# A change to a kernel

A Trainium2 kernel in Tile for eight cores. Each change is traced through the code before it is run; then its result is given, and at the end why.

## The inputs

From the reference program:

~~~python
kernel_name = 'mk_macaron_d1_jaxref_r8_043eac'
_drawn_inputs = setup_float32
def setup_float32(seed: int=0):
    np.random.seed(seed)
    _w = jnp.asarray
    def _L0_attn_setup():
        import jax, jax.numpy as jnp
        import numpy as np
        from jax import lax
        N_EMBD = 128
        N_HEAD = 16
        HEAD_DIM = N_EMBD // N_HEAD
        EPS = 1e-06
        B, T = (4, 256)
        def _feature_map(x):
            return jax.nn.elu(x) + 1.0
        key = jax.random.key(0)
        ks = jax.random.split(key, 5)
        scale = 1.0 / np.sqrt(N_EMBD)
        return {'x': jax.random.normal(ks[0], (B, T, N_EMBD), jnp.float32), 'W_attn': jax.random.normal(ks[1], (N_EMBD, 3 * N_EMBD), jnp.float32) * scale, 'b_attn': jax.random.normal(ks[2], (3 * N_EMBD,), jnp.float32) * 0.01, 'W_proj': jax.random.normal(ks[3], (N_EMBD, N_EMBD), jnp.float32) * scale, 'b_proj': jax.random.normal(ks[4], (N_EMBD,), jnp.float32) * 0.01}
    _L0_attn_in = _L0_attn_setup()
    def _L0_ffn_setup():
        import jax, jax.numpy as jnp
        import numpy as np
        B, S = (4, 64)
        H = 128
        I = 352
        E = 8
        K = 2
        IS = 176
        key = jax.random.key(0)
        ks = jax.random.split(key, 8)
        def init(k, shape, fan_in):
            return (jax.random.normal(k, shape, jnp.float32) / np.sqrt(fan_in)).astype(jnp.float32)
        return {'hidden_states': jax.random.normal(ks[0], (B, S, H), jnp.float32), 'gate_w': init(ks[1], (H, E), H), 'Wg': init(ks[2], (E, H, I), H), 'Wu': init(ks[3], (E, H, I), H), 'Wd': init(ks[4], (E, I, H), I), 'Sg': init(ks[5], (H, IS), H), 'Su': init(ks[6], (H, IS), H), 'Sd': init(ks[7], (IS, H), IS)}
    _L0_ffn_in = _L0_ffn_setup()
    _d = {'L0_attn_x': _L0_attn_in['x'], 'L0_attn_W_attn': _L0_attn_in['W_attn'], 'L0_attn_b_attn': _L0_attn_in['b_attn'], 'L0_attn_W_proj': _L0_attn_in['W_proj'], 'L0_attn_b_proj': _L0_attn_in['b_proj'], 'L0_ffn_gate_w': _L0_ffn_in['gate_w'], 'L0_ffn_Wg': _L0_ffn_in['Wg'], 'L0_ffn_Wu': _L0_ffn_in['Wu'], 'L0_ffn_Wd': _L0_ffn_in['Wd'], 'L0_ffn_Sg': _L0_ffn_in['Sg'], 'L0_ffn_Su': _L0_ffn_in['Su'], 'L0_ffn_Sd': _L0_ffn_in['Sd']}
    _x0 = _d['L0_attn_x']
    _d['L0_attn_x'] = jax.random.normal(jax.random.fold_in(jax.random.key(0), 1), (32, 256, 128), dtype=_x0.dtype)
    del _x0
    return _d
def setup_float32(seed=0):
    import zlib
    import numpy as np
    out = dict(_drawn_inputs(seed))
    spreads = {}
    factors = {'L0_attn_b_attn': 3.526, 'L0_attn_b_proj': 3.795}
    for name, (base, spread) in spreads.items():
        noise = np.random.default_rng([zlib.crc32(name.encode()), seed]).standard_normal(out[name].shape)
        drawn = base * np.exp(spread * noise) if base else spread * noise
        out[name] = jnp.asarray(drawn.astype(out[name].dtype))
    for name, factor in factors.items():
        out[name] = (out[name] * factor).astype(out[name].dtype)
    return out
def setup_inputs():
    return {k: jnp.asarray(v).astype(jnp.bfloat16) for k, v in setup_float32(0).items()}
~~~

## The kernel

This version passes the check below. Lines that stand in the diff are not repeated here, as marked.

~~~python
from concourse import bass, mybir
F32 = mybir.dt.float32
BF = mybir.dt.bfloat16
ALU = mybir.AluOpType
ACT = mybir.ActivationFunctionType
AX = mybir.AxisListType
def input_shard_spec():
    return {"L0_attn_x": (("core_a", "core_b", "hbm"), None, None)}
def kernel(tc, ins, outs):
    nc = tc.nc
    out = outs[0]
    x_d = ins["L0_attn_x"]
    E, H, I = ins["L0_ffn_Wg"].shape
    IS = ins["L0_ffn_Sg"].shape[1]
    NTOK = x_d.shape[0] * x_d.shape[1]
    NT = NTOK // 128
    NB = NT // 2
    EI = E * I
# ... lines 19 to 87 stand in the diff
        nc.vector.tensor_sub(out=gc[:], in0=gw[:], in1=pgw[:])
        gch = cst.tile([128, E], BF, name="gch")
        nc.vector.tensor_copy(out=gch[:], in_=gc[:])
        gcl = cst.tile([128, E], BF, name="gcl")
        nc.vector.tensor_sub(out=gcl[:], in0=gc[:], in1=gch[:])
        cross = {}
        for t in range(NR):
# ... lines 95 to 106 stand in the diff
            st = wk.tile([128, 2, 6], F32, name="st")
            mv = wk.tile([128, 2, 2], F32, name="mv")
            for i in range(2):
                nc.vector.bn_stats(out=st[:, i, :], in_=src[:, i, :])
            for i in range(2):
                nc.vector.bn_aggr(out=mv[:, i, :], in_=st[:, i, :])
            ve = wk.tile([128, 2], F32, name="ve")
            nc.gpsimd.tensor_scalar_add(out=ve[:], in0=mv[:, :, 1], scalar1=1e-5)
            rs = wk.tile([128, 2], F32, name="rs")
            nc.gpsimd.tensor_tensor(out=rs[:], in0=ve[:], in1=mhalf[:], op=ALU.pow)
            return mv, rs
        def apply_ln(eng, dst, src, mv, rs):
# ... lines 119 to 334 stand in the diff
~~~

## The check

Each version is built for the chip and then run in the instruction-level simulator with its race detector on. The run must end, and the outputs must be finite and agree with the reference within bounds. A version can fail by a data race, a semaphore race, a deadlock, NaN or inf, wrong values, a read of memory that it has not written, or a refusal by the build. The simulator fills memory that was never written with NaN and refuses most reads of bytes that still belong to an earlier tile. Tile gives a tile its slot at its first write; tiles of one tag take their slots in the order in which the code first writes them, while other ready work may be reordered; a deadlock over slots is found when the kernel is built.

## Change 1, to the kernel above

~~~diff
--- before.py
+++ after.py
@@ -19,69 +19,54 @@
     TOT = EI + IS
     NI = (TOT + 127) // 128
     NR = EI // 128
+    PAD = NI * 128
+    NS = NI // 2
     NH, HD = 16, 8
     from contextlib import ExitStack
     with ExitStack() as es:
         cst = es.enter_context(tc.tile_pool(name="cst", bufs=1))
-        wk = es.enter_context(tc.tile_pool(name="wk", bufs=3))
-        hp = es.enter_context(tc.tile_pool(name="hp", bufs=4))
+        wk = es.enter_context(tc.tile_pool(name="wk", bufs=2))
+        xp = es.enter_context(tc.tile_pool(name="xp", bufs=3))
+        hp = es.enter_context(tc.tile_pool(name="hp", bufs=6))
+        sgp = es.enter_context(tc.tile_pool(name="sgp", bufs=14))
         pg = es.enter_context(tc.tile_pool(name="pg", bufs=2, space=bass.MemoryType.PSUM))
         pu = es.enter_context(tc.tile_pool(name="pu", bufs=2, space=bass.MemoryType.PSUM))
         po = es.enter_context(tc.tile_pool(name="po", bufs=1, space=bass.MemoryType.PSUM))
         pm = es.enter_context(tc.tile_pool(name="pm", bufs=3, space=bass.MemoryType.PSUM))
+        dr = es.enter_context(tc.tile_pool(name="dr", bufs=3, space=bass.MemoryType.DRAM))
         xb = cst.tile([128, NT, 128], BF, name="xb")
-        dr = es.enter_context(tc.tile_pool(name="dr", bufs=3, space=bass.MemoryType.DRAM))
         xf = x_d[:, :, :].flatten_outer_dims().rearrange("(t p) h -> p t h", p=128)
-        nc.sync.dma_start(out=xb[:, 0:2, :], in_=xf[:, 0:2, :])
-        Wg = cst.tile([128, TOT], BF, name="Wg")
-        Wu = cst.tile([128, TOT], BF, name="Wu")
+        Wg = cst.tile([128, PAD], BF, name="Wg")
+        Wu = cst.tile([128, PAD], BF, name="Wu")
         Wd = cst.tile([128, NI, 128], BF, name="Wd")
         gw = cst.tile([128, E], BF, name="gw")
         Wa = cst.tile([128, 3 * H], BF, name="Wa")
         Wp = cst.tile([128, H], BF, name="Wp")
-        ba = cst.tile([2, 3 * H], BF, name="ba")
-        bp = cst.tile([1, H], BF, name="bp")
+        ba = cst.tile([128, 3 * H], BF, name="ba")
+        bp = cst.tile([128, H], BF, name="bp")
+        nc.sync.dma_start(out=xb[:, 0:2, :], in_=xf[:, 0:2, :])
+        nc.scalar.dma_start(out=gw[:], in_=ins["L0_ffn_gate_w"][:, :])
+        nc.sync.dma_start(out=xb[:, 2:NT, :], in_=xf[:, 2:NT, :])
         nc.scalar.dma_start(out=Wg[:, 0:EI].rearrange("h (e i) -> h e i", e=E),
                             in_=ins["L0_ffn_Wg"][:, :, :].rearrange("e h i -> h e i"))
-        nc.sync.dma_start(out=gw[:], in_=ins["L0_ffn_gate_w"][:, :])
-        nc.sync.dma_start(out=xb[:, 2:NT, :], in_=xf[:, 2:NT, :])
         nc.sync.dma_start(out=Wu[:, 0:EI].rearrange("h (e i) -> h e i", e=E),
                           in_=ins["L0_ffn_Wu"][:, :, :].rearrange("e h i -> h e i"))
-        nc.scalar.dma_start(out=Wd[:, 0:NR, :],
-                            in_=ins["L0_ffn_Wd"][:, :, :].flatten_outer_dims().rearrange("(t p) h -> p t h", p=128))
         nc.sync.dma_start(out=Wg[:, EI:TOT], in_=ins["L0_ffn_Sg"][:, :])
         nc.sync.dma_start(out=Wu[:, EI:TOT], in_=ins["L0_ffn_Su"][:, :])
-        nc.sync.dma_start(out=Wd[:, NR, :], in_=ins["L0_ffn_Sd"][0:128, :])
-        nc.sync.dma_start(out=Wd[0:IS - 128, NR + 1, :], in_=ins["L0_ffn_Sd"][128:IS, :])
-        nc.sync.dma_start(out=Wa[:], in_=ins["L0_attn_W_attn"][:, :])
-        nc.sync.dma_start(out=Wp[:], in_=ins["L0_attn_W_proj"][:, :])
-        nc.gpsimd.memset(ba[:], 1.0)
-        nc.sync.dma_start(out=ba[0:1, :], in_=ins["L0_attn_b_attn"][:].rearrange("(o f) -> o f", o=1))
-        nc.sync.dma_start(out=bp[:], in_=ins["L0_attn_b_proj"][:].rearrange("(o f) -> o f", o=1))
         ident = cst.tile([128, 128], BF, name="ident")
         nc.gpsimd.memset(ident[:], 1.0)
         nc.gpsimd.affine_select(out=ident[:], in_=ident[:], pattern=[[-1, 128]], compare_op=ALU.is_equal,
                                 fill=0.0, base=0, channel_multiplier=1)
         mhalf = cst.tile([128, 2], F32, name="mhalf")
         nc.gpsimd.memset(mhalf[:], -0.5)
-        tri = cst.tile([128, 128], BF, name="tri")
-        nc.gpsimd.memset(tri[:], 1.0)
-        nc.gpsimd.affine_select(out=tri[:], in_=tri[:], pattern=[[1, 128]], compare_op=ALU.is_ge,
-                                fill=0.0, base=0, channel_multiplier=-1)
-        bd = cst.tile([128, NH], F32, name="bd")
-        nc.gpsimd.memset(bd[:], 1.0)
-        nc.gpsimd.affine_select(out=bd[:], in_=bd[:], pattern=[[-HD, NH]], compare_op=ALU.is_ge,
-                                fill=0.0, base=0, channel_multiplier=1)
-        nc.gpsimd.affine_select(out=bd[:], in_=bd[:], pattern=[[HD, NH]], compare_op=ALU.is_ge,
-                                fill=0.0, base=HD - 1, channel_multiplier=-1)
-        jm = cst.tile([128, 4], F32, name="jm")
-        nc.vector.tensor_reduce(out=jm[:], in_=bd[:].rearrange("p (g j) -> p j g", j=4), op=ALU.add, axis=AX.X)
-        ones = cst.tile([2, 256], BF, name="ones")
-        nc.gpsimd.memset(ones[:], 1.0)
-        mone = cst.tile([128, 1], F32, name="mone")
-        nc.gpsimd.memset(mone[:], -1.0)
         jmat = cst.tile([128, 128], BF, name="jmat")
-        nc.gpsimd.memset(jmat[:], 1.0 / 128)
+        nc.vector.memset(jmat[:], 1.0 / 128)
+        warm = cst.tile([128, 1], F32, name="warm")
+        nc.scalar.activation(out=warm[:], in_=mhalf[:, 0:1], func=ACT.Silu)
+        NCP = 3
+        ccp = [cst.tile([128, 2, 128], BF, name=f"ccp{k}") for k in range(NCP)]
+        for k in range(NCP):
+            nc.vector.memset(ccp[k][:], 0.0)
         pgw = pm.tile([128, E], F32, name="pgw", tag="m")
         nc.tensor.matmul(pgw[:], jmat[:], gw[:], start=True, stop=True)
         gc = cst.tile([128, E], F32, name="gc")
@@ -95,12 +80,47 @@
             e0, e1 = (128 * t) // I, (128 * t + 127) // I
             if e0 != e1:
                 cross[t] = (e0, e1, e1 * I - 128 * t)
+        cidx = {t: k for k, t in enumerate(cross)}
         Wx = cst.tile([128, max(1, len(cross)), 2, 128], BF, name="Wx")
-        nc.gpsimd.memset(Wx[:], 0.0)
-        for k, (t, (e0, e1, sp)) in enumerate(cross.items()):
-            nc.gpsimd.tensor_copy(out=Wx[:, k, 0, 0:sp], in_=Wu[:, 128 * t:128 * t + sp])
-            nc.gpsimd.tensor_copy(out=Wx[:, k, 1, sp:128], in_=Wu[:, 128 * t + sp:128 * t + 128])
-        cidx = {t: k for k, t in enumerate(cross)}
+        bd = cst.tile([128, NH], F32, name="bd")
+        jm = cst.tile([128, 4], F32, name="jm")
+        tri = cst.tile([128, 128], BF, name="tri")
+        ones = cst.tile([128, 256], BF, name="ones")
+        mone = cst.tile([128, 1], F32, name="mone")
+        def late_setup():
+            nc.vector.memset(Wx[:], 0.0)
+            nc.vector.memset(Wg[:, TOT:PAD], 0.0)
+            nc.vector.memset(Wu[:, TOT:PAD], 0.0)
+            nc.vector.memset(Wd[:, NI - 1, :], 0.0)
+            nc.vector.memset(ba[:], 0.0)
+            nc.vector.memset(ba[32:33, 0:2 * H], 1.0)
+            nc.vector.memset(bp[:], 0.0)
+            nc.vector.memset(ones[:], 1.0)
+            nc.vector.memset(mone[:], -1.0)
+            nc.scalar.dma_start(out=Wd[:, 0:NR, :],
+                                in_=ins["L0_ffn_Wd"][:, :, :].flatten_outer_dims().rearrange("(t p) h -> p t h", p=128))
+            nc.sync.dma_start(out=Wd[:, NR, :], in_=ins["L0_ffn_Sd"][0:128, :])
+            nc.sync.dma_start(out=Wd[0:IS - 128, NR + 1, :], in_=ins["L0_ffn_Sd"][128:IS, :])
+            yield
+            for k, (t, (e0, e1, sp)) in enumerate(cross.items()):
+                nc.gpsimd.tensor_copy(out=Wx[:, k, 0, 0:sp], in_=Wu[:, 128 * t:128 * t + sp])
+                nc.gpsimd.tensor_copy(out=Wx[:, k, 1, sp:128], in_=Wu[:, 128 * t + sp:128 * t + 128])
+            yield
+            nc.sync.dma_start(out=Wa[:], in_=ins["L0_attn_W_attn"][:, :])
+            nc.sync.dma_start(out=Wp[:], in_=ins["L0_attn_W_proj"][:, :])
+            nc.sync.dma_start(out=ba[0:1, :], in_=ins["L0_attn_b_attn"][:].rearrange("(o f) -> o f", o=1))
+            nc.sync.dma_start(out=bp[0:1, :], in_=ins["L0_attn_b_proj"][:].rearrange("(o f) -> o f", o=1))
+            nc.gpsimd.memset(tri[:], 1.0)
+            nc.gpsimd.affine_select(out=tri[:], in_=tri[:], pattern=[[1, 128]], compare_op=ALU.is_ge,
+                                    fill=0.0, base=0, channel_multiplier=-1)
+            yield
+            nc.gpsimd.memset(bd[:], 1.0)
+            nc.gpsimd.affine_select(out=bd[:], in_=bd[:], pattern=[[-HD, NH]], compare_op=ALU.is_ge,
+                                    fill=0.0, base=0, channel_multiplier=1)
+            nc.gpsimd.affine_select(out=bd[:], in_=bd[:], pattern=[[HD, NH]], compare_op=ALU.is_ge,
+                                    fill=0.0, base=HD - 1, channel_multiplier=-1)
+            nc.vector.tensor_reduce(out=jm[:], in_=bd[:].rearrange("p (g j) -> p j g", j=4), op=ALU.add, axis=AX.X)
+        X0 = [xb[:, 2 * b:2 * b + 2, :] for b in range(NB)]
         X1 = [cst.tile([128, 2, 128], F32, name=f"x1_{b}") for b in range(NB)]
         X2 = [cst.tile([128, 2, 128], F32, name=f"x2_{b}") for b in range(NB)]
         def stats(src):
@@ -119,216 +139,272 @@
             for i in range(2):
                 eng.tensor_scalar(out=dst[:, i, :], in0=src[:, i, :], scalar1=mv[:, i, 0:1],
                                   scalar2=rs[:, i:i + 1], op0=ALU.subtract, op1=ALU.mult)
-        def prep(src, raw):
+        npre = [0]
+        def prep(src, raw, res, first=False):
             mv, rs = stats(src)
+            yield
             hi = wk.tile([128, 2, 128], BF, name="hi")
-            pt = pm.tile([128, 2, 256], BF, name="pt", tag="m")
-            xT = wk.tile([128, 2, 256], BF, name="xT")
-            pl = pm.tile([128, 2, E], F32, name="pl", tag="m")
+            xT = xp.tile([128, 2, 256], BF, name="xT")
             if raw:
+                pt = pm.tile([128, 2, 256], BF, name="pt", tag="m")
+                for i in range(2):
+                    nc.tensor.transpose(pt[:, 1, 128 * i:128 * i + 128], src[:, i, :], ident[:])
                 apply_ln(nc.vector, hi, src, mv, rs)
-                for i in range(2):
-                    nc.tensor.transpose(pt[:, 1, 128 * i:128 * i + 128], src[:, i, :], ident[:])
+                yield
                 for i in range(2):
                     nc.tensor.transpose(pt[:, 0, 128 * i:128 * i + 128], hi[:, i, :], ident[:])
                 nc.scalar.copy(out=xT[:], in_=pt[:])
+                res["xT"] = xT
+                yield
+                pl = pm.tile([128, 2, E], F32, name="pl", tag="m")
                 for i in range(2):
                     xs = xT[:, 1, 128 * i:128 * i + 128]
                     nc.tensor.matmul(pl[:, i, :], xs, gch[:], start=True, stop=False)
                     nc.tensor.matmul(pl[:, i, :], xs, gcl[:], start=False, stop=True)
             else:
                 xn = wk.tile([128, 2, 128], F32, name="xn")
-                apply_ln(nc.vector, xn, src, mv, rs)
+                apply_ln(nc.gpsimd, xn, src, mv, rs)
+                yield
                 nc.gpsimd.tensor_copy(out=hi[:], in_=xn[:])
                 lo = wk.tile([128, 2, 128], BF, name="lo")
                 nc.gpsimd.tensor_sub(out=lo[:], in0=xn[:], in1=hi[:])
+                yield
+                pt = pm.tile([128, 2, 256], BF, name="pt", tag="m")
                 for i in range(2):
                     nc.tensor.transpose(pt[:, 0, 128 * i:128 * i + 128], hi[:, i, :], ident[:])
                 for i in range(2):
                     nc.tensor.transpose(pt[:, 1, 128 * i:128 * i + 128], lo[:, i, :], ident[:])
                 nc.scalar.copy(out=xT[:], in_=pt[:])
+                res["xT"] = xT
+                yield
+                pl = pm.tile([128, 2, E], F32, name="pl", tag="m")
                 for i in range(2):
                     nc.tensor.matmul(pl[:, i, :], xT[:, 0, 128 * i:128 * i + 128], gw[:], start=True, stop=False)
                     nc.tensor.matmul(pl[:, i, :], xT[:, 1, 128 * i:128 * i + 128], gw[:], start=False, stop=True)
-            lg = wk.tile([128, 2, E], F32, name="lg")
-            if raw:
-                for i in range(2):
-                    nc.vector.tensor_scalar_mul(out=lg[:, i, :], in0=pl[:, i, :], scalar1=rs[:, i:i + 1])
-            else:
-                nc.vector.tensor_copy(out=lg[:], in_=pl[:])
             mx = wk.tile([128, 2, 8], F32, name="mx")
             for i in range(2):
-                nc.vector.max(out=mx[:, i, :], in_=lg[:, i, :])
+                nc.vector.max(out=mx[:, i, :], in_=pl[:, i, :])
             sm = wk.tile([128, 2, 1], F32, name="sm")
             nc.vector.tensor_add(out=sm[:], in0=mx[:, :, 0:1], in1=mx[:, :, 1:2])
             z = wk.tile([128, 2, E], F32, name="z")
-            nc.vector.scalar_tensor_tensor(out=z[:], in0=lg[:], scalar=2.0, in1=sm[:].to_broadcast([128, 2, E]),
-                                           op0=ALU.mult, op1=ALU.subtract)
+            nc.vector.scalar_tensor_tensor(out=z[:], in0=sm[:].to_broadcast([128, 2, E]), scalar=-0.5, in1=pl[:],
+                                           op0=ALU.mult, op1=ALU.add)
+            mk = wk.tile([128, 2, E], F32, name="mk")
+            nc.vector.tensor_tensor(out=mk[:], in0=pl[:], in1=mx[:, :, 1:2].to_broadcast([128, 2, E]), op=ALU.is_ge)
             th = wk.tile([128, 2, E], F32, name="th")
-            nc.scalar.activation(out=th[:], in_=z[:], func=ACT.Tanh, scale=0.5)
-            mk = wk.tile([128, 2, E], F32, name="mk")
-            nc.vector.tensor_tensor(out=mk[:], in0=lg[:], in1=mx[:, :, 1:2].to_broadcast([128, 2, E]), op=ALU.is_ge)
-            cc = wk.tile([128, 2, E], BF, name="cc")
-            nc.vector.scalar_tensor_tensor(out=cc[:], in0=th[:], scalar=1.0, in1=mk[:], op0=ALU.add, op1=ALU.mult)
-            pc = pm.tile([E, 256], BF, name="pc", tag="m")
+            if raw:
+                for i in range(2):
+                    nc.scalar.activation(out=th[:, i, :], in_=z[:, i, :], func=ACT.Tanh, scale=rs[:, i:i + 1])
+            else:
+                nc.scalar.activation(out=th[:], in_=z[:], func=ACT.Tanh)
+            yield
+            cc = ccp[npre[0] % NCP]
+            npre[0] += 1
+            nc.vector.scalar_tensor_tensor(out=cc[:, :, 0:E], in0=th[:], scalar=1.0, in1=mk[:], op0=ALU.add,
+                                           op1=ALU.mult)
+            yield
+            pc = pm.tile([128, 256], BF, name="pc", tag="m")
             for i in range(2):
                 nc.tensor.transpose(pc[:, 128 * i:128 * i + 128], cc[:, i, :], ident[:])
             cT = wk.tile([E, 256], BF, name="cT")
-            nc.scalar.mul(out=cT[:], in_=pc[:], mul=0.5)
+            nc.scalar.mul(out=cT[:], in_=pc[0:E, :], mul=0.5)
             cd = dr.tile([E, 256], BF, name="cd")
             nc.sync.dma_start(out=cd[:], in_=cT[:])
             cb = wk.tile([128, E, 256], BF, name="cb")
             nc.sync.dma_start(out=cb[:], in_=cd[:].partition_broadcast(128))
-            xc = wk.tile([128, E, 256], BF, name="xc")
-            for e0, e1, eng in ((0, 2, nc.vector), (2, 3, nc.gpsimd), (3, 4, nc.gpsimd), (4, 6, nc.vector),
-                                (6, 7, nc.gpsimd), (7, 8, nc.gpsimd)):
-                eng.tensor_tensor(out=xc[:, e0:e1, :], in0=cb[:, e0:e1, :],
-                                  in1=xT[:, 0:1, :].to_broadcast([128, e1 - e0, 256]), op=ALU.mult)
-            return xT, xc
-        def ffn(src, dst, pr):
-            xT, xc = pr
-            acc = po.tile([128, 2, 128], F32, name="acc")
-            for t0 in range(0, NI, 2):
-                g = pg.tile([128, 2, 256], F32, name="g")
-                u = pu.tile([128, 2, 256], F32, name="u")
-                rows = [min(128, TOT - 128 * (t0 + j)) for j in range(2)]
-                for j in range(2):
-                    t, r = t0 + j, rows[j]
-                    nc.tensor.matmul(g[0:r, j, :], Wg[:, 128 * t:128 * t + r], xT[:, 0, :], start=True, stop=True)
-                for j in range(2):
-                    t, r = t0 + j, rows[j]
-                    if t >= NR:
-                        nc.tensor.matmul(u[0:r, j, :], Wu[:, 128 * t:128 * t + r], xT[:, 0, :], start=True, stop=True)
-                    elif t in cross:
-                        e0, e1, sp = cross[t]
-                        nc.tensor.matmul(u[:, j, :], Wx[:, cidx[t], 0, :], xc[:, e0, :], start=True, stop=False)
-                        nc.tensor.matmul(u[:, j, :], Wx[:, cidx[t], 1, :], xc[:, e1, :], start=False, stop=True)
-                    else:
-                        nc.tensor.matmul(u[:, j, :], Wu[:, 128 * t:128 * t + 128], xc[:, (128 * t) // I, :],
-                                         start=True, stop=True)
-                sg = hp.tile([128, 2, 256], BF, name="sg")
-                hh = hp.tile([128, 2, 256], BF, name="hh")
-                if rows[0] == rows[1]:
-                    nc.scalar.activation(out=sg[:], in_=g[:], func=ACT.Silu)
-                    nc.vector.tensor_tensor(out=hh[:], in0=u[:], in1=sg[:], op=ALU.mult)
-                else:
-                    for j in range(2):
-                        r = rows[j]
-                        nc.scalar.activation(out=sg[0:r, j, :], in_=g[0:r, j, :], func=ACT.Silu)
-                        nc.vector.tensor_tensor(out=hh[0:r, j, :], in0=u[0:r, j, :], in1=sg[0:r, j, :], op=ALU.mult)
-                for j in range(2):
-                    t, r = t0 + j, rows[j]
-                    for i in range(2):
-                        nc.tensor.matmul(acc[:, i, :], hh[0:r, j, 128 * i:128 * i + 128], Wd[0:r, t, :],
-                                         start=(t == 0 and i == 0), stop=(t == NI - 1 and i == 1),
-                                         skip_group_check=True)
-            nc.vector.scalar_tensor_tensor(out=dst, in0=acc[:], scalar=0.5, in1=src, op0=ALU.mult, op1=ALU.add)
+            yield
+            xc = xp.tile([128, E, 256], BF, name="xc")
+            res["xc"] = xc
+            for e in range(E):
+                eng = nc.gpsimd
+                if first and e in (0, 1, 3, 5, 6):
+                    eng = nc.vector
+                eng.tensor_tensor(out=xc[:, e, :], in0=cb[:, e, :], in1=xT[:, 0, :], op=ALU.mult)
+                if e % 2 == 1:
+                    yield
         def attn(src, dst):
             mv, rs = stats(src)
+            yield
             hi = wk.tile([128, 2, 128], BF, name="hia")
-            apply_ln(nc.vector, hi, src, mv, rs)
+            apply_ln(nc.gpsimd, hi, src, mv, rs)
+            v1 = wk.tile([128, 2, NH, HD + 1], BF, name="v1")
+            nc.gpsimd.memset(v1[:, :, :, HD:HD + 1], 1.0)
+            yield
             pt = pm.tile([128, 256], BF, name="pta", tag="m")
             for i in range(2):
                 nc.tensor.transpose(pt[:, 128 * i:128 * i + 128], hi[:, i, :], ident[:])
             xT = wk.tile([128, 256], BF, name="xTa")
             nc.scalar.copy(out=xT[:], in_=pt[:])
+            yield
             pqk = pm.tile([128, 2, 256], F32, name="pqk", tag="m")
             for c in range(2):
                 nc.tensor.matmul(pqk[:, c, :], Wa[:, 128 * c:128 * c + 128], xT[:], start=True, stop=False)
                 nc.tensor.matmul(pqk[:, c, :], ba[:, 128 * c:128 * c + 128], ones[:], start=False, stop=True)
             ex = wk.tile([128, 2, 256], F32, name="ex")
             nc.scalar.activation(out=ex[:], in_=pqk[:], func=ACT.Exp, bias=mone[:])
+            yield
+            pv = pm.tile([128, 2, 128], F32, name="pv", tag="m")
+            for i in range(2):
+                nc.tensor.matmul(pv[:, i, :], xT[:, 128 * i:128 * i + 128], Wa[:, 256:384], start=True, stop=False)
+                nc.tensor.matmul(pv[:, i, :], ones[:, 0:128], ba[:, 256:384], start=False, stop=True)
             phi = wk.tile([128, 2, 256], BF, name="phi")
             nc.vector.scalar_tensor_tensor(out=phi[:], in0=ex[:], scalar=1.0, in1=pqk[:], op0=ALU.min, op1=ALU.max)
+            nc.scalar.copy(out=v1[:, :, :, 0:HD], in_=pv[:].rearrange("p i (h d) -> p i h d", h=NH))
+            yield
             qm = wk.tile([128, 4, 256], BF, name="qm")
             for j in range(4):
-                nc.gpsimd.tensor_scalar_mul(out=qm[:, j, :], in0=phi[:, 0, :], scalar1=jm[:, j:j + 1])
-            pv = pm.tile([128, 2, 128], F32, name="pv", tag="m")
-            for i in range(2):
-                nc.tensor.matmul(pv[:, i, :], xT[:, 128 * i:128 * i + 128], Wa[:, 256:384], start=True, stop=False)
-                nc.tensor.matmul(pv[:, i, :], ones[0:1, 0:128], ba[0:1, 256:384], start=False, stop=True)
-            v1 = wk.tile([128, 2, NH, HD + 1], BF, name="v1")
-            nc.gpsimd.memset(v1[:, :, :, HD:HD + 1], 1.0)
-            for i in range(2):
-                nc.scalar.copy(out=v1[:, i, :, 0:HD], in_=pv[:, i, :].rearrange("p (h d) -> p h d", h=NH))
+                nc.vector.tensor_scalar_mul(out=qm[:, j, :], in0=phi[:, 0, :], scalar1=jm[:, j:j + 1])
             pk = pm.tile([128, 128], BF, name="pk", tag="m")
             nc.tensor.transpose(pk[:], phi[:, 1, 0:128], ident[:])
             kt = wk.tile([128, 128], BF, name="kt")
             nc.scalar.copy(out=kt[:], in_=pk[:])
-            pkv = pm.tile([128, NH, HD + 1], F32, name="pkv", tag="m")
-            nc.tensor.matmul(pkv[:], kt[:], v1[:, 0, :, :], start=True, stop=True)
+            yield
+            yb = wk.tile([128, 2, 128], BF, name="yb")
             kv = wk.tile([128, NH, HD + 1], BF, name="kv")
-            nc.vector.tensor_tensor(out=kv[:], in0=pkv[:], in1=bd[:].to_broadcast([128, NH, HD + 1])
-                                    if False else bd[:].rearrange("p (h o) -> p h o", o=1).to_broadcast([128, NH, HD + 1]),
-                                    op=ALU.mult)
-            yb = wk.tile([128, 2, 128], BF, name="yb")
-            for i in range(2):
-                py = pm.tile([128, NH, HD + 1], F32, name="py", tag="m")
-                S = wk.tile([128, NH, 128], BF, name="S")
-                for q in range(4):
-                    ps = pm.tile([128, 4, 128], F32, name="ps", tag="m")
-                    nc.tensor.matmul(ps[:], phi[32 * q:32 * q + 32, 1, 128 * i:128 * i + 128],
-                                     qm[32 * q:32 * q + 32, :, 128 * i:128 * i + 128], start=True, stop=True)
-                    sl = S[:, 4 * q:4 * q + 4, :]
-                    if q % 2 == 0:
-                        nc.vector.tensor_tensor(out=sl, in0=ps[:],
-                                                in1=tri[:].rearrange("p (o t) -> p o t", o=1).to_broadcast([128, 4, 128]),
-                                                op=ALU.mult)
-                    else:
-                        nc.scalar.copy(out=sl, in_=ps[:])
-                        nc.gpsimd.affine_select(out=sl, in_=sl, pattern=[[0, 4], [1, 128]], compare_op=ALU.is_ge,
-                                                fill=0.0, base=0, channel_multiplier=-1)
-                for h in range(NH):
-                    nc.tensor.matmul(py[:, h, :], S[:, h, :], v1[:, i, h, :], start=(h == 0), stop=(i == 0 and h == NH - 1),
-                                     skip_group_check=True)
-                if i == 1:
-                    nc.tensor.matmul(py[:], phi[:, 0, 128:256], kv[:], start=False, stop=True, skip_group_check=True)
+            def norm(py, i):
                 dn = wk.tile([128, NH, 1], F32, name="dn")
                 nc.vector.tensor_scalar_add(out=dn[:], in0=py[:, :, HD:HD + 1], scalar1=1e-6)
                 rd = wk.tile([128, NH, 1], F32, name="rd")
                 nc.vector.reciprocal(out=rd[:], in_=dn[:])
                 nc.vector.tensor_tensor(out=yb[:, i, :].rearrange("p (h d) -> p h d", h=NH), in0=py[:, :, 0:HD],
                                         in1=rd[:].to_broadcast([128, NH, HD]), op=ALU.mult)
+            for i in range(2):
+                S = wk.tile([128, NH, 128], BF, name="S")
+                for q0 in (0, 2):
+                    pss = []
+                    for q in (q0, q0 + 1):
+                        ps = pm.tile([128, 4, 128], F32, name="ps", tag="m")
+                        nc.tensor.matmul(ps[:], phi[32 * q:32 * q + 32, 1, 128 * i:128 * i + 128],
+                                         qm[32 * q:32 * q + 32, :, 128 * i:128 * i + 128], start=True, stop=True)
+                        pss.append(ps)
+                    for q, ps in zip((q0, q0 + 1), pss):
+                        sl = S[:, 4 * q:4 * q + 4, :]
+                        if q % 2 == 0:
+                            nc.vector.tensor_tensor(out=sl, in0=ps[:],
+                                                    in1=tri[:].rearrange("p (o t) -> p o t", o=1).to_broadcast([128, 4, 128]),
+                                                    op=ALU.mult)
+                        else:
+                            nc.scalar.copy(out=sl, in_=ps[:])
+                            nc.gpsimd.affine_select(out=sl, in_=sl, pattern=[[0, 4], [1, 128]], compare_op=ALU.is_ge,
+                                                    fill=0.0, base=0, channel_multiplier=-1)
+                    yield
+                    if i == 0 and q0 == 0:
+                        pkv = pm.tile([128, NH, HD + 1], F32, name="pkv", tag="m")
+                        nc.tensor.matmul(pkv[:], kt[:], v1[:, 0, :, :], start=True, stop=True)
+                        nc.vector.tensor_tensor(out=kv[:], in0=pkv[:],
+                                                in1=bd[:].rearrange("p (h o) -> p h o", o=1).to_broadcast([128, NH, HD + 1]),
+                                                op=ALU.mult)
+                        yield
+                yield
+                py = pm.tile([128, NH, HD + 1], F32, name="py", tag="m")
+                for h in range(NH):
+                    nc.tensor.matmul(py[:, h, :], S[:, h, :], v1[:, i, h, :], start=(h == 0), stop=(i == 0 and h == NH - 1),
+                                     skip_group_check=True)
+                if i == 1:
+                    nc.tensor.matmul(py[:], phi[:, 0, 128:256], kv[:], start=False, stop=True, skip_group_check=True)
+                norm(py, i)
+                yield
             pyT = pm.tile([128, 256], BF, name="pyT", tag="m")
             for i in range(2):
                 nc.tensor.transpose(pyT[:, 128 * i:128 * i + 128], yb[:, i, :], ident[:])
             yT = wk.tile([128, 256], BF, name="yT")
             nc.scalar.copy(out=yT[:], in_=pyT[:])
+            yield
             pp = pm.tile([128, 2, 128], F32, name="pp", tag="m")
             for i in range(2):
                 nc.tensor.matmul(pp[:, i, :], yT[:, 128 * i:128 * i + 128], Wp[:], start=True, stop=False)
-                nc.tensor.matmul(pp[:, i, :], ones[0:1, 0:128], bp[:], start=False, stop=True)
+                nc.tensor.matmul(pp[:, i, :], ones[:, 0:128], bp[:], start=False, stop=True)
             nc.vector.tensor_add(out=dst, in0=pp[:], in1=src)
         ob = [cst.tile([128, 2, 128], BF, name=f"ob{b}") for b in range(NB)]
         every = [cst.tile([128, 8, 2, 128], BF, name=f"ev{b}") for b in range(NB)]
         of = out[:, :, :].flatten_outer_dims().rearrange("(r t p) h -> p r t h", r=8, p=128)
-        X0 = [xb[:, 2 * b:2 * b + 2, :] for b in range(NB)]
+        R1 = [{} for _ in range(NB)]
+        R2 = [{} for _ in range(NB)]
         with tc.collective(replica_groups=[list(range(8))], shared_outs=[e[:] for e in every], sems=NB) as cc_:
-            def f2(b, pr):
-                ffn(X2[b][:], ob[b][:], pr)
+            def send(b):
                 cc_.remote_dma_broadcast_einops(every[b][:], ob[b][:], remote_sem=cc_.sems[b],
                                                 repeat="R p t f -> S p R t f")
                 cc_.wait_inc(cc_.sems[b], 16, acquire=[every[b][:]])
                 for i in range(2):
                     nc.sync.dma_start(out=of[:, :, 2 * b + i, :], in_=every[b][:, :, i, :])
-            p = {}
-            p[0] = prep(X0[0], True)
-            p[1] = prep(X0[1], True)
-            ffn(X0[0], X1[0][:], p[0])
-            p[2] = prep(X0[2], True)
-            attn(X1[0][:], X2[0][:])
-            ffn(X0[1], X1[1][:], p[1])
-            p[3] = prep(X0[3], True)
-            attn(X1[1][:], X2[1][:])
-            ffn(X0[2], X1[2][:], p[2])
-            p[4] = prep(X2[0], False)
-            attn(X1[2][:], X2[2][:])
-            ffn(X0[3], X1[3][:], p[3])
-            p[5] = prep(X2[1], False)
-            attn(X1[3][:], X2[3][:])
-            f2(0, p[4])
-            p[6] = prep(X2[2], False)
-            f2(1, p[5])
-            p[7] = prep(X2[3], False)
-            f2(2, p[6])
-            f2(3, p[7])
+            slots = [(1, 0), (1, 1), (1, 2), (2, 0), (1, 3), (2, 1), (2, 2), (2, 3)]
+            late = late_setup()
+            jobs = [
+                [late, 2, 2, 6],
+                [prep(X0[1], True, R1[1]), 10, 0, 9],
+                [prep(X0[2], True, R1[2]), 10, 10, 21],
+                [attn(X1[0][:], X2[0][:]), 16, 15, 27],
+                [prep(X2[0][:], False, R2[0]), 11, 27, 37],
+                [attn(X1[1][:], X2[1][:]), 16, 27, 42],
+                [prep(X0[3], True, R1[3]), 10, 36, 46],
+                [attn(X1[2][:], X2[2][:]), 16, 40, 54],
+                [prep(X2[1][:], False, R2[1]), 11, 47, 59],
+                [prep(X2[2][:], False, R2[2]), 11, 58, 70],
+                [attn(X1[3][:], X2[3][:]), 16, 63, 75],
+                [prep(X2[3][:], False, R2[3]), 11, 75, 83],
+            ]
+            done = [0] * len(jobs)
+            def side(s, upto=None):
+                for k, (gen, n, s0, s1) in enumerate(jobs):
+                    if s < s0:
+                        continue
+                    want = n if s >= s1 else (n * (s - s0 + 1)) // (s1 - s0 + 1)
+                    while done[k] < want:
+                        done[k] += 1
+                        next(gen, None)
+                    if s == s1:
+                        for _ in gen:
+                            pass
+            for k, _ in enumerate(prep(X0[0], True, R1[0], first=True)):
+                if k in (2, 4):
+                    next(late)
+            NSTEP = NS * len(slots)
+            LAG = 2
+            pend = []
+            acc = [None]
+            def down(job):
+                s, hh = job
+                slot, p = divmod(s, NS)
+                lay, b = slots[slot]
+                if p == 0:
+                    acc[0] = po.tile([128, 2, 128], F32, name="acc")
+                a = acc[0]
+                for j in range(2):
+                    t = 2 * p + j
+                    for i in range(2):
+                        nc.tensor.matmul(a[:, i, :], hh[:, j, 128 * i:128 * i + 128], Wd[:, t, :],
+                                         start=(t == 0 and i == 0), stop=(t == NI - 1 and i == 1),
+                                         skip_group_check=True)
+                if p == NS - 1:
+                    src, dst = (X0[b], X1[b][:]) if lay == 1 else (X2[b][:], ob[b][:])
+                    nc.vector.scalar_tensor_tensor(out=dst, in0=a[:], scalar=0.5, in1=src, op0=ALU.mult, op1=ALU.add)
+                    if lay == 2:
+                        send(b)
+            for s in range(NSTEP + LAG):
+                if s < NSTEP:
+                    slot, p = divmod(s, NS)
+                    lay, b = slots[slot]
+                    r = (R1 if lay == 1 else R2)[b]
+                    xT, xc = r["xT"], r["xc"]
+                    g = pg.tile([128, 2, 256], F32, name="g")
+                    u = pu.tile([128, 2, 256], F32, name="u")
+                    for j in range(2):
+                        t = 2 * p + j
+                        nc.tensor.matmul(g[:, j, :], Wg[:, 128 * t:128 * t + 128], xT[:, 0, :], start=True, stop=True)
+                    sg = sgp.tile([128, 2, 256], BF, name="sg")
+                    nc.scalar.activation(out=sg[:], in_=g[:], func=ACT.Silu)
+                    for j in range(2):
+                        t = 2 * p + j
+                        if t in cross:
+                            e0, e1, sp = cross[t]
+                            nc.tensor.matmul(u[:, j, :], Wx[:, cidx[t], 0, :], xc[:, e0, :], start=True, stop=False)
+                            nc.tensor.matmul(u[:, j, :], Wx[:, cidx[t], 1, :], xc[:, e1, :], start=False, stop=True)
+                        else:
+                            rhs = xT[:, 0, :] if t >= NR else xc[:, (128 * t) // I, :]
+                            nc.tensor.matmul(u[:, j, :], Wu[:, 128 * t:128 * t + 128], rhs, start=True, stop=True)
+                    hh = hp.tile([128, 2, 256], BF, name="hh")
+                    nc.vector.tensor_tensor(out=hh[:], in0=u[:], in1=sg[:], op=ALU.mult)
+                    pend.append((s, hh))
+                    side(s)
+                if s >= LAG:
+                    down(pend.pop(0))
~~~

### Trace

1. The hunks in order.
 - Pools: `wk` goes from 3 to 2, `hp` to 6; new `xp` (3) and `sgp` (14).
 - Constants: `Wg`/`Wu` padded to `PAD`; `ba`, `bp`, `ones` grow to 128 rows; new `warm` and `ccp`.
 - `late_setup`: a generator holding memsets, weight DMAs, `Wx`, `bd`, `jm`, `tri`.
 - `prep`: a generator; gate reads `pl` in PSUM directly; `cc` is a zero-padded `ccp` tile; `xT`/`xc` go to `xp`.
 - `attn`: a generator; some work changes engine; bias matmuls contract over 128 rows.
 - Main: a 96-step FFN pipeline with `side(s)` and a `down` lagging by 2.

2. Sizes. EI = 8·352 = 2816, TOT = 2992, NI = 24, NR = 22, PAD = 3072, NS = 12, NB = 4. NSTEP = 96. Tiles t = 2p, 2p+1 cover 0..23 exactly.

3. Do padded columns bring NaN? Tile 23 covers columns 2944..3071, of which 2992..3071 come from `nc.vector.memset(Wg[:, TOT:PAD], 0.0)` and the same for `Wu`. There g = 0, Silu(0) = 0, u = 0, so hh = 0. `Wd[:, NI - 1, :]` is zeroed and then rows 0:48 are loaded by a DMA written after it. Every byte that `Wd[:, t, :]` reads has a writer.

4. When does `late` run? Raw `prep` yields after stats, LN, `xT`, `th`, `cc`, `cb`, and four times in `xc`: 10. With k = 2 and 4, two calls run the memsets with the `Wd` DMAs, then the `Wx` copies, all before s = 0. The job `[late, 2, 2, 6]` gives want 0, 0, 1, 1, 2, so `Wa`/`ba`/`bp`/`tri` come at s = 4 and `bd`/`jm` at s = 6. The first `attn` starts at s = 15. Each writer precedes its reader in program order.

5. Does a step look up `r["xc"]` too early? X0[1] drains at 9, needed at 12. X0[2] drains at 21, needed at 24. X0[3] drains at 46, needed at 48. X2[1] drains at 59, needed at 60; X2[2] at 70, needed at 72; X2[3] at 83, needed at 84. The odd one is X2[0], job 27..37, needed at s = 36.

6. X2[0] by hand. Its yields are stats, LN, lo, `xT`, `th`, `cc`, `cb`, then four: 11. At s = 35 want = 11·9//11 = 9, so `res["xc"]` is set (call 8) and e = 0..3 are written. Step 36 uses tiles 0, 1, both expert 0. `side(36)` writes e = 4, 5. Step 37 uses tile 2 (experts 0 and 1) and tile 3 (expert 1); `side(37)` drains e = 6, 7. The lookup exists and every slice read is already written.

7. Is X1 or X2 read before it is written? X1[0]: slot 0 ends at s = 11, `down` runs at 13, attention starts at 15. X1[1]: 25 against 27. X1[2]: 37 against 40. X1[3]: 61 against 63. At s = 27, `attn` of block 0 stands earlier in `jobs` and drains before `prep(X2[0])` first advances. At s = 75 the same order holds for block 3. The other two X2 jobs start after 42 and 54. All are written first.

8. Can `wk` with two slots block itself? The test is whether a third tile of a tag is first written while two earlier ones still have readers later in the code. The stats tag `rs` lives to `th` in raw prep. At s = 27 X2[0] and X1[1] both take stats and both apply LN at 28. X0[3] takes stats at 37 and uses `rs` last in call 4, at s = 40; X1[2]'s stats come at 40, later in `jobs`. X0[2]'s `rs` ends at 14, before the stats at 15. At most two are live.

9. Attention tiles. X1[1] (27..42) overlaps X1[2] (40..54), so `phi`, `v1`, `xTa` hold at most two. `S` takes two per block; X1[2] reaches its first at call 7, s = 46, after X1[1] has drained. `cb` overlaps only between X2[0] and X0[3]. No cycle there.

10. `xp` with three slots. Order: X0[0], X0[1], X0[2], X2[0], X0[3], X2[1], X2[2], X2[3]. The fourth reuses a slot last read at s = 11; the fifth at 23; the sixth at 35, first written from 47; the seventh at 47, written from 58; the eighth at 59, written from 75. Each reuse follows the last read.

11. PSUM. Banks: pg 2, pu 2, po 1, pm 3 = 8. Across yields only raw `pt` and `pqk` are held. Call 5 of `attn` adds `pv` to `pqk`: two; a pair of `ps` is two; even with one `pt` held the count is three. The two `ps` matmuls use different row tiles but separate tiles, hence separate banks; the Trainium skill's PSUM page says that different row tiles are not able to access the same PSUM bank at the same time. `acc`: only t = 0, i = 0 has `start`; the page says that this clears the bank's bits, so i = 1 overwrites first and adds later. The single `po` slot frees at the `scalar_tensor_tensor` written before the next p = 0.

12. Gate mathematics. z = pl − 0.5·(m1+m2); tanh(rs·z) equals the old tanh(0.5·(2lg − sm)) since lg = rs·pl, and rs > 0 keeps the mask. Each vector instruction takes one PSUM input, within that page's limit. `ccp` columns 8..127 stay zero; `pc[0:E, :]` is what is kept.

13. Biases. Row 0 of `ba` is the bias and row 32 is 1.0 only for columns 0:256; all else is zero. Hence q and k get bias + 1 and v only the bias, as before. `bp` has row 0 only. Start partition 32 is a quadrant start.

14. Engines. The moved `apply_ln` on `nc.gpsimd` reads X1/X2, `mv`, `rs`, all SBUF; the `xc` products are SBUF too. No GpSimd operand is in PSUM. The `v1` copy has three free dimensions on both sides. `hh` has three live at LAG 2 against six slots.

15. `send` keeps its semaphore per block, its increment of 16 and its separate `every[b]`; it runs after each block's last `down`, in order 0..3.

16. The riskiest new access is `r["xc"]` at s = 36, with its producer unfinished; the count 9 at s = 35 closes it. Two-slot `wk` comes next and closes by the job windows. A pass is forecast, with some doubt left for builder rules on the new operand forms.

Verdict before the run: it passes the check (chance of passing: 86 in 100).

### Result

The version passed the check.

## Why change 1 passed

A near version read memory that it had not written, or went out of bounds:

~~~text
concourse.bass_interp.WorkerFailure: Worker process crashed during simulation: 1 (exit code 1), 2 (exit code 1), 3 (exit code 1), 4 (exit code 1), 5 (exit code 1), 6 (exit code 1), 7 (exit code 1), 8 (exit code 1)
Worker 1 raised RuntimeError: Attempt to read data for sbuf tensor Wx_162 (id: 25) accessed memory that's uninitialized
(The other workers' errors are in this exception's `raised`, and on stderr.)
~~~

From that version to this one:

~~~diff
--- before.py
+++ after.py
@@ -329,6 +329,7 @@
                     nc.sync.dma_start(out=of[:, :, 2 * b + i, :], in_=every[b][:, :, i, :])
             slots = [(1, 0), (1, 1), (1, 2), (2, 0), (1, 3), (2, 1), (2, 2), (2, 3)]
+            late = late_setup()
             jobs = [
-                [late_setup(), 4, 0, 6],
+                [late, 2, 2, 6],
                 [prep(X0[1], True, R1[1]), 10, 0, 9],
                 [prep(X0[2], True, R1[2]), 10, 10, 21],
@@ -355,6 +356,7 @@
                         for _ in gen:
                             pass
-            for _ in prep(X0[0], True, R1[0], first=True):
-                pass
+            for k, _ in enumerate(prep(X0[0], True, R1[0], first=True)):
+                if k in (2, 4):
+                    next(late)
             NSTEP = NS * len(slots)
             LAG = 2
~~~

The easiest place to break was `Wx`. The change moves its writes out of straight-line setup into the generator `late_setup`, so they exist only once that generator is advanced. Its first reader in the main loop is tile 2 (columns 256 to 383, across experts 0 and 1 at 352), so `Wx[:, cidx[t], 0, :]` is read at s = 1.

What keeps it right is `if k in (2, 4):` with `next(late)` while the first `prep` is drained. The first call runs `nc.vector.memset(Wx[:], 0.0)` and the `Wd` DMAs, the second the `tensor_copy` pairs into `Wx`, both before s = 0. The job `[late, 2, 2, 6]` then supplies the two remaining parts at s = 4 and s = 6.

The near version had `[late_setup(), 4, 0, 6]` and no early calls. Its want is 4·(s+1)//7: 0 at s = 0, 1 at s = 1, 2 at s = 3. `side(s)` stands after the matmuls of its step, so at s = 1 nothing had written `Wx`. The message names `Wx_162` as uninitialized, which fits that read. The rule comes from the message and the code: a matmul's read of a tile, as of `Wx` here, needs a writer earlier in program order.

On a chip. No chip run of this version is shown, and a pass in the simulator leaves that open.

The trace in hindsight. The forecast was right. Step 4 decided it: two `late` calls before s = 0, then s = 4 and s = 6. Recounting 2·(s−1)//5 gives 0, 0, 1, 1, 2 for s = 2 to 6, as written.

Step 16 ranks `r["xc"]` at s = 36 as the riskiest access; the near run shows that `Wx` at s = 1 was the closer one, though step 4 had closed it without naming tile 2.

Step 14 says "`hh` has three live at LAG 2 against six slots", which recounts correctly: `down` for s−2 follows the write at s.

Step 9 is wrong that `cb` overlaps between X2[0] and X0[3]. Only their job windows do: X2[0] writes its `cb` in call 7 at s = 33 and last reads it at s = 37, and X0[3] first writes its own in call 6 at s = 42. No two `cb` tiles are live together, so the conclusion of no cycle stands.

The pass settles the doubt about builder rules on the new operand forms in step 16, for the build and simulator only.

To carry over. When setup writes move into a generator advanced on a schedule, count for each buffer which call writes it and at which step, and compare with the first reading step, noting whether the advance stands before or after that step's reads.
